# A change to a kernel

A Trainium2 kernel in raw Bass. Each change is traced through the code before it is run; then its result is given, and at the end why.

## The inputs

From the reference program:

~~~python
kernel_name = 'mk_xattn_ffn_d1_seqx_r4_e16d03'
~~~

The reference program's inputs, by name, type and shape:

~~~text
x: float32 [4, 512, 512]
ctx_2048: float32 [4, 512, 512]
L0_ffn_w_router: float32 [512, 128]
L0_ffn_w_gate: float32 [512, 2048]
L0_ffn_w_up: float32 [512, 2048]
L0_ffn_w_down: float32 [256, 512]
L0_ffn_amplitudes: float32 [128, 8, 2]
L0_ffn_expert_scale: float32 [128]
L0_ffn_shared_w_gate: float32 [512, 512]
L0_ffn_shared_w_up: float32 [512, 512]
L0_ffn_shared_w_down: float32 [512, 512]
~~~

## The kernel

This version passes the check below. Parts that the changes do not touch are left out, as marked.

~~~python
from contextlib import ExitStack
import concourse.bass as bass
from concourse import mybir
ALU = mybir.AluOpType
ACT = mybir.ActivationFunctionType
AX = mybir.AxisListType
F32 = mybir.dt.float32
F16 = mybir.dt.float16
BF16 = mybir.dt.bfloat16
U32 = mybir.dt.uint32
I32 = mybir.dt.int32
ABSMAX = bass.bass_isa.ReduceOp.absmax
# ... lines 13 to 31 left out
    def sync(self, back=0):
        self.eng.wait_ge(self.sem, self.base + (self.n - back))
    def end(self):
        assert self.n == self.per_tile, (self.n, self.per_tile)
def settle(eng, passed):
    eng.sem_inc(passed, 1)
def wait_at(eng, sem, value):
    if value > 0:
        eng.wait_ge(sem, value)
def build(nc, x, ctx, w_router, w_gate, w_up, w_down, amplitudes, expert_scale,
          s_gate, s_up, s_down, out):
    B, S, D = x.shape
    E = w_router.shape[1]
    I = w_down.shape[0]
    K = w_gate.shape[1] // I
    TOPK = 4
    KC = D // P
    NB = S // P
    TILES = B * NB
    CW = 512
    KPC = CW // I
    PAIRS = K // KPC
# ... lines 54 to 60 stand in the diff
    HK = KC // 2
    UNIT = HK * CW
    CHUNKS = 2 + 2 * (PAIRS + 1)
    DOWN = CHUNKS - 1
    GROUPS = [(0, 3)] + [(n, min(n + 2, CHUNKS)) for n in range(3, CHUNKS, 2)]
    assert IS == CW and D == CW and E == P and NB == 4 and KPC == 2 and KC == 4
    SLOT = {1: 0, 2: 1, 3: 2, 4: 3, 5: 5, 6: 6, 7: 4, 8: 0, 9: 1, 10: 2, DOWN: 3}
    ORDER = list(range(DOWN)) + [DOWN]
    LENT = {9: 5, 10: 6}
    def chunk(p):
        return 1 + 2 * (p + 1)
    def slot_before(n):
        return max([m for m in range(1, n) if SLOT[m] == SLOT[n]], default=None)
    def slot_uses(n):
        return len([m for m in range(1, n + 1) if SLOT[m] == SLOT[n]])
    x_t = x.rearrange("b s d -> (b s) d")
    ctx_t = ctx.rearrange("b s d -> (b s) d")
    out_t = out.rearrange("b s d -> (b s) d")
    with ExitStack() as stack:
        def sb(name, shape, dt=F32):
            return stack.enter_context(nc.sbuf_tensor(name, shape, dt))
        def sem(name):
# ... lines 83 to 113 left out
        ctx_qT = sb("ctx_qT", [P, B, KC, S], BF16)
        ctx_scale = sb("ctx_scale", [P, TILES, KC])
        stage = [sb(f"stage{i}", [P, KC * CW])[:] for i in range(3)]
        stage.append(ctx_qT[:, 1:B].rearrange("p b c n -> p (b c n)").bitcast(F32))
# ... lines 118 to 146 left out
        logit = sb("logit", [P, E])
# ... lines 148 to 153 left out
        before = sb("before", [P, E])
# ... lines 155 to 197 left out
        RING = len(ring)
# ... lines 199 to 236 left out
        logit_full, top_step, exp_done = sem("logit_full"), sem("top_step"), sem("exp_done")
# ... lines 238 to 249 left out
        t_made, t_hi_done, t_lo_done = sem("t_made"), sem("t_hi_done"), sem("t_lo_done")
        t_stored = [sem(f"t_stored{i}") for i in range(3)]
        ring_in = [sem(f"ring_in{i}") for i in range(RING)]
        p1_full, p2_full, p3_full = sem("p1_full"), sem("p2_full"), sem("p3_full")
        p4_full, p5_full, p6_full, p7_full = sem("p4_full"), sem("p5_full"), sem("p6_full"), sem("p7_full")
        seeded, s5_kept, sw_kept = sem("seeded"), sem("s5_kept"), sem("sw_kept")
        silu_a, silu_b = sem("silu_a"), sem("silu_b")
        up_a_sum, up_b_sum = sem("up_a_sum"), sem("up_b_sum")
        part_two = [sem("part_a"), sem("part_b")]
        mix_two = [sem("mix_a"), sem("mix_b")]
        sums_made, sums_hi_done, sums_lo_done = sem("sums_made"), sem("sums_hi_done"), sem("sums_lo_done")
        sumsT_in = [sem("sumsT_hi_in"), sem("sumsT_lo_in")]
        tail_hi, tailT_in = sem("tail_hi"), [sem("tailT_hi_in"), sem("tailT_lo_in")]
        CTX_LANE, CTX_MASKS, CTX_ROUNDS = 4, 2, 2
        STAT_STEPS, RSTD_STEPS, XQ_STEPS, X_ROUNDS, ATT_STEPS, LN_STEPS = 4, 2, 7, 2, 16, 4
        TOP_STEPS, HID_STEPS, MIX_STEPS, MIX_ACC = 10, 6, 6, 2 * PAIRS - 1
        W_STEPS = [9] + [7] * (len(GROUPS) - 1)
        W_BASE = [sum(W_STEPS[:g]) for g in range(len(GROUPS) + 1)]
        SUMS, T_MADE = 4, 4
        HI, LO = 0, 1
        def lanes():
            out = [("ctx", 0)] + [("w", g) for g in range(len(GROUPS))]
# ... lines 272 to 283 stand in the diff
                front = t + 1 < TILES
                out += [("coef", t)] + [("weight", t + 1)] * front
            return out
        def uses1():
            def lane(what, i):
                return [("flip_" + what, i), ("spread_" + what, i)]
            out = lane("ctx", 0) + [("x", 0)] + lane("w", 0) + lane("w", 1) + [("x", 1)]
            out += lane("w", 2) + lane("w", 3) + [("z", 1)]
            for t in range(1, TILES):
                if t == 1:
                    out += [("x", 2), ("flip_w", 4), ("spread_w", 4)] + lane("w", 5) + lane("ctx", 1)
                if ctx_lanes_in(t):
                    out += lane("ctx", ctx_lanes_in(t))
            return out
        USES = [uses0(), uses1()]
        TURNS = [[use for use in uses if use[0] in ("ctx", "x", "z")] for uses in USES]
        def turn_of(bank, kind, i):
            return TURNS[bank].index((kind, i))
        def use(t, p):
            if t < T0:
                return (PAIRS + 1) * t + (1 + p)
# ... lines 305 to 311 stand in the diff
        def zT_of(t, h):
            if t < T0:
                return zT[h][:, t % 2]
            far = (t - T0) // 2 % 2
            return ((zT[h][:, 0], zT_next[h]), (zT_far[h], zT[h][:, 1]))[far][t % 2]
        def wait_mixed(eng, t, n):
            if t < T0:
                wait_at(eng, mix_acc, MIX_ACC * t + n)
            else:
                wait_at(eng, mix_two[t % 2], MIX_ACC * ((t - T0) // 2) + n)
        def units():
            out = []
            for s in range(SUPERS):
                last = s == SUPERS - 1
                for g in range(QUADS):
                    q = QUADS * s + g
                    before = [(4, q - 1)] if g else []
                    out += before + [(5, q)] if last and g == QUADS - 1 else [(5, q)] + before
                    out += [(6, q), (7, q)]
                out += [(4, QUADS * s + QUADS - 1)]
            return out
        UNITS = units()
# ... lines 334 to 345 left out
        def wait_scale(eng, n):
            group = [first <= n < end for first, end in GROUPS].index(True)
# ... lines 348 to 374 left out
        def _(sp):
            def load_ctx(b, k):
                c = b * NB + k
                if b > 0:
                    wait_ctx_rounded(sp, c - NB)
                sp.dma_start(ctx_in[:, k, :], ctx_t[c * P:(c + 1) * P, :]).then_inc(ctx_loaded[k], 16)
# ... lines 381 to 424 left out
            def load_quad(q):
                if q == 0:
                    wait_ready(sp, 10)
                    wait_first_tile(sp, 10)
                else:
                    sp.wait_ge(t_lo_done, 4 * q)
                n = chunk(q - 1)
                src, col = ((s_gate, s_up), 0) if n <= 2 else ((w_gate, w_up), (n - 3) // 2 * CW)
                for i in range(2):
                    sp.dma_start(stage[i].rearrange("p (c w) -> p c w", c=KC),
                                 src[i][:, col:col + CW].rearrange("(c p) w -> p c w", p=P)).then_inc(t_in[i], 16)
            def store_unit(q, j):
                sp.wait_ge(t_lo_done, 4 * q + j + 1)
                sp.dma_start(t_units[4 * q + KINDS[j]], t_out[out_of(j)]).then_inc(t_stored[out_of(j)], 16)
            def load_unit(u):
# ... lines 440 to 444 left out
                else:
                    was, at = UNITS[u - RING]
                    sp.wait_ge(P_FULL[was], at + 1)
# ... lines 448 to 461 left out
            def turn_z(t):
# ... lines 463 to 466 left out
                if t > T0:
                    sp.wait_ge(ctx_round_pool, CTX_ROUNDS * (B * NB - 2))
                    for i in range(2):
                        sp.wait_ge(ctxT_in[i], 8 * NB * (B - 1))
# ... lines 471 to 481 left out
                    wait_ready(sp, DOWN)
                sp.wait_ge(ctx_round_pool, CTX_ROUNDS * (c - 1))
                sp.dma_start_transpose(ctx_qT[:, b, :, k * P:(k + 1) * P], ctx_q[:, c % 2, :]).then_inc(ctxT_in[c % 2], 16)
            def store(s):
                sp.wait_ge(down_read, s + 1)
                sp.dma_start(out_t[s * P:(s + 1) * P, :], y_out[:, s % 2, :]).then_inc(stored[s % 2], 16)
            load_ctx(0, 0)
            load_x(0)
            for k in range(1, NB):
                load_ctx(0, k)
            load_chunk(0)
            load_chunk(1)
            sp.dma_start(amp[:], amplitudes).then_inc(small_in, 16)
            sp.dma_start(escale[:], expert_scale.rearrange("(e o) -> e o", o=1)).then_inc(small_in, 16)
            load_chunk(2)
            load_x(1)
            for n in (3, 4, 5, 6):
                load_chunk(n)
            load_x(2)
            for n in (7, 8, 9, 10, DOWN):
                load_chunk(n)
# ... lines 503 to 539 stand in the diff
            turn_h(LEAD - 1)
            for u in range(RING):
                load_unit(u)
            store(LEAD - 1)
            turn_z(LEAD + 1)
            load_x(LEAD + 4)
            turn_z(LEAD + 2)
            turn_sums(0)
            for s in range(SUPERS):
                a, b, c, d, e, f = (T0 + 2 * s + i for i in (0, 1, 2, 3, -2, -1))
                front, ahead = c < TILES, c + 2 < TILES
                more = lambda *those: [load_unit(4 * QUADS * s + i + RING) for i in those
                                       if 4 * QUADS * s + i + RING < len(UNITS)]
                if s > 0:
                    turn_h(e)
                more(0, 1)
                turn_h(f)
                if front:
                    turn_x(c)
                more(2)
                if s > 0:
                    store(e)
                more(3)
                if front:
# ... lines 564 to 572 left out
                if not front:
                    turn_shared()
                more(7, 8, 9, 10)
                if front:
# ... lines 577 to 580 left out
                if front:
                    turn_z(d)
                more(14)
                if front:
# ... lines 585 to 593 left out
        def _(pool):
# ... lines 595 to 602 left out
            def round_ctx(c):
                k = c % NB
                ch = Chain(pool, ctx_round_pool, CTX_ROUNDS, c if c < 2 else c - 2)
                pool.wait_ge(ctx_mask, CTX_MASKS * (c + 1))
                ch.did(nc.gpsimd.tensor_tensor(ctx_in[:, k], ctx_in[:, k], ctx_m[:, k % 2], ALU.add))
                ch.sync()
                if c >= NB + 2:
                    pool.wait_ge(ctxT_in[c % 2], 16 * ((c - NB) // 2))
                elif c >= NB:
                    pool.wait_ge(turned0, turn_of(HI, "ctx", c - 2) + 1)
                ch.did(nc.gpsimd.tensor_tensor(ctx_q[:, k % 2], ctx_in[:, k], ctx_m[:, k % 2], ALU.subtract))
                ch.end()
# ... lines 615 to 636 left out
            def mix_parts(t, p, n=None):
                first = (n if n is not None else p) == 0
# ... lines 639 to 647 left out
                if first:
# ... lines 649 to 655 left out
            def make_unit(q, j):
                half = HK * CW
                gate, up = stage[0], stage[1]
                b11, b21, b12, b22 = gate[:, 0:half], gate[:, half:], up[:, 0:half], up[:, half:]
                for i in range(2):
                    pool.wait_ge(t_in[i], 16 * (q + 1))
                wait_at(pool, t_made, 4 * q + j)
                if j == 0:
                    nc.gpsimd.tensor_tensor(b11, b12, b11, ALU.subtract).then_inc(t_made, 1)
                elif j == 1:
                    nc.gpsimd.tensor_tensor(b12, b22, b12, ALU.subtract).then_inc(t_made, 1)
                elif j == 2:
                    nc.gpsimd.tensor_tensor(b22, b22, b11, ALU.subtract).then_inc(t_made, 1)
                else:
                    nc.gpsimd.tensor_tensor(b21, b21, b22, ALU.subtract).then_inc(t_made, 1)
            pool.wait_ge(made, 6)
            rstd_of(0)
            round_ctx(0)
            round_ctx(1)
            round_x(0)
            rstd_of(1)
            rstd2_of(0)
            round_x(1)
            rstd_of(2)
            rstd2_of(1)
            mix_parts(0, 0)
            round_x(2)
            mix_parts(0, 1)
            mix_parts(0, 2)
# ... lines 685 to 693 stand in the diff
                for c in early + late:
                    round_ctx(c)
# ... lines 696 to 704 stand in the diff
            rstd2_of(LEAD + 1)
            mix_parts(LEAD, 0)
            mix_parts(LEAD, 1)
            rstd2_of(LEAD + 2)
            mix_parts(LEAD, 2)
            rstd_of(LEAD + 3)
            for s in range(SUPERS):
                a, b, c, d, f = (T0 + 2 * s + i for i in (0, 1, 2, 3, -1))
                front, ahead = c < TILES, c + 2 < TILES
                mix_parts(f, 3)
                if front:
                    round_x(c)
                    rstd_of(d)
                    round_x(d)
                mix_parts(a, 0)
                mix_parts(b, 0)
                if front:
                    rstd2_of(c)
                mix_parts(a, 1)
                mix_parts(b, 1)
                if front:
# ... lines 726 to 736 left out
        def _(act):
# ... lines 738 to 744 left out
            def scale_ctx(c):
                k = c % NB
                act.wait_ge(ctx_lane, CTX_LANE * (c // NB + 1))
                for kc in range(KC):
                    part_k = ctx_in[:, k, kc * P:(kc + 1) * P]
                    ins = nc.scalar.activation(part_k, part_k, ACT.Copy, scale=ctx_mul[:, k, kc:kc + 1])
                ins.then_inc(ctx_scaled_act, 1)
# ... lines 752 to 772 left out
            def norm2(t):
# ... lines 774 to 778 left out
                if t > T0:
                    act.wait_ge(ctx_round_pool, CTX_ROUNDS * (B * NB - 2))
# ... lines 781 to 797 left out
            def exps(t):
                nc.scalar.preload_act_table(ACT.Exp)
                act.wait_ge(top_step, TOP_STEPS * t + 4)
                nc.scalar.activation(prob[:], logit[:], ACT.Exp, bias=neg_max[:], accum_out=prob_sum[:]
                                     ).then_inc(exp_done, 1)
                nc.scalar.preload_act_table(ACT.Silu)
            def keep_weight(t):
                act.wait_ge(weight_turned, t + 1)
                wait_at(act, coef_full, t)
                nc.scalar.copy(weightT[:], turn_ps[0][:, side]).then_inc(weightT_kept, 1)
# ... lines 808 to 851 left out
            def hi_unit(q, j):
                half, out = HK * CW, out_of(j)
                src = stage[(0, 1, 1, 0)[j]][:, (0, 0, half, half)[j]:][:, 0:half]
                n = chunk(q - 1)
                act.wait_ge(t_made, 4 * q + j + 1)
                wait_scale(act, n)
                if out == 2:
                    act.wait_ge(att_full, KC * NB)
                elif q == 0 and j < 2:
                    wait_ready(act, 10)
                wait_at(act, t_stored[out], 16 * (out_uses(out, q) + (j == 3)))
                nc.scalar.activation(t_out[out][:, 0:UNIT], src, ACT.Copy, scale=w_scale[:, n:n + 1]
                                     ).then_inc(t_hi_done, 1)
# ... lines 865 to 902 left out
            def sums_hi(s):
                act.wait_ge(sums_made, SUMS * (s + 1))
                act.wait_ge(ctx_round_pool, CTX_ROUNDS * (B * NB - 2))
                wait_at(act, sumsT_in[HI], 16 * s)
                nc.scalar.copy(sums16[HI], sums32).then_inc(sums_hi_done, 1)
            norm1(0)
            scale_ctx(2)
# ... lines 910 to 913 left out
            scale_ctx(3)
# ... lines 915 to 930 left out
            exps(0)
            split_w(3)
            sum_w(7)
            split_w(4)
            keep_weight(0)
            abs_shared(0)
            split_w(5)
            sum_w(8)
            silus(0, 0)
            norm1(2)
            norm2(1)
            split_w(6)
            split_w(7)
            keep_z(1)
            silus(0, 1)
            sum_w(9)
            silus(0, 2)
            sum_w(10)
            exps(1)
            split_w(8)
            silus(0, 3)
            for t in range(1, LEAD):
                early, late = ctx_turns(t)
# ... lines 954 to 998 stand in the diff
            h_hi(LEAD - 1)
            silus(LEAD, 0)
            abs_shared(LEAD)
            norm2(LEAD + 1)
            silus(LEAD, 1)
            silus(LEAD, 2)
            norm2(LEAD + 2)
            sums_hi(0)
            silus(LEAD, 3)
            exps(LEAD + 1)
            for s in range(SUPERS):
                a, b, c, d, f = (T0 + 2 * s + i for i in (0, 1, 2, 3, -1))
                front = c < TILES
                G = QUADS * s
                seed(G)
                keep_s5(G)
                if front:
# ... lines 1016 to 1026 stand in the diff
                keep_weight(b)
                silus_b(G)
                keep_sw(G + 1)
                abs_shared(b)
                silus_a(G + 1)
                if not front:
                    h_hi_shared()
                seed(G + 2)
                keep_s5(G + 2)
                silus_b(G + 1)
                keep_sw(G + 2)
                silus_a(G + 2)
                if front:
                    norm2(c)
                    seed(G + 3)
                    keep_s5(G + 3)
                    silus_b(G + 2)
# ... lines 1044 to 1053 stand in the diff
                    silus(a, 3)
                    silus_b(G + 2)
                    seed(G + 3)
                    keep_s5(G + 3)
                    keep_sw(G + 3)
                    silus_a(G + 3)
                    silus_b(G + 3)
                    h_hi(a)
                    silu_half(0)
                    silu_half(1)
            keep_h32()
        @block.tensor
        def _(pe):
            HI_LO = ((0, 0), (0, 1), (1, 0))
            def bank_free(bank, kind, i):
                at = USES[bank].index((kind, i))
                if at == 0:
                    return
                was, n = USES[bank][at - 1]
                if was == "weight":
                    pe.wait_ge(weightT_kept, n + 1)
                elif was == "coef":
# ... lines 1076 to 1096 left out
            def flip_w(g):
                first, end = GROUPS[g]
                pe.wait_ge(w_summed, end)
                bank_free(LO, "flip_w", g)
                nc.tensor.transpose(turn_ps[1][0:end - first, side], w_max[:, first:end], ident32[:]
                                    ).then_inc(lane_flipped, 1)
            def spread_w(g):
                first, end = GROUPS[g]
                n = end - first
# ... lines 1106 to 1124 left out
            def attend(t, kc):
# ... lines 1126 to 1223 left out
            def turn_weight(t):
                pe.wait_ge(top_step, TOP_STEPS * (t + 1) - 2)
                bank_free(HI, "weight", t)
                nc.tensor.transpose(turn_ps[0][:, side], weight[:], ident32[:]).then_inc(weight_turned, 1)
            def coefs(t):
                pe.wait_ge(weightT_kept, t + 1)
                bank_free(HI, "coef", t)
                if t == 0:
                    pe.wait_ge(mix_step, MIX_STEPS)
                nc.tensor.matmul(turn_ps[0][:, SIDE:SIDE + K], weightT[:], mix[:], start=True, stop=True
                                 ).then_inc(coef_full, 1)
            def down(t):
                if t == 0:
                    wait_ready(pe, DOWN)
                last_in = t + 2 if t < T0 or t % 2 else t + 3
                pe.wait_ge(att_step, ATT_STEPS * min(last_in, LAST) + 3 * NB)
                wait_at(pe, down_read, t)
                n = 0
                for a, w in HI_LO:
                    if w == 0:
                        pe.wait_ge(hT_in[a], 16 * (t + 1))
                    for hc in range(HC):
                        mm = nc.tensor.matmul(even_ps[:], hT[a][:, hc, :], wd[w][:, hc, :],
                                              start=(n == 0), stop=(n == 3 * HC - 1))
                        n += 1
                mm.then_inc(down_full, 1)
# ... lines 1250 to 1345 left out
            def p6(G):
                pe.wait_ge(seeded, G + 1)
                product((gate_ps, up_ps)[G % 2][1], G // QUADS, left_sum(2), unit(6, G), False, p6_full)
# ... lines 1349 to 1389 left out
            for kc in range(KC):
                attend(0, kc)
# ... lines 1392 to 1394 left out
            pair32(-1, {1: lambda: flip_w(1), 4: lambda: spread_w(1), 6: lambda: [turn_x(1), attend(1, 0)]})
            pair32(0, {2: lambda: [attend(1, 1), flip_w(2)], 4: lambda: spread_w(2), 5: lambda: attend(1, 2),
                       7: lambda: [turn_weight(0), attend(1, 3)]})
            pair32(1, {2: lambda: coefs(0), 5: lambda: flip_w(3), 7: lambda: spread_w(3)})
            pair32(2, {5: lambda: [turn_z(1, HI), turn_z(1, LO)]})
            pair32(3, {0: lambda: route(1)})
            for t in range(1, LEAD):
                s, u = t - 1, t + 1
                shared = {4: lambda: turn_weight(t)}
# ... lines 1404 to 1406 left out
                if t == 2:
                    shared[3] = lambda: down(0)
                shared[6] = lambda: attend(u, 0)
                shared[7] = lambda: attend(u, 1)
                pair(t, -1, shared)
                zero = {0: lambda: coefs(t), 2: lambda: attend(u, 2), 6: lambda: attend(u, 3)}
                if t == 1:
                    zero[0] = lambda: [spread_w(4), coefs(1)]
                    zero[4] = lambda: flip_w(5)
                if t == 2:
                    zero[0] = lambda: [coefs(2), flip_ctx(1)]
                    zero[5] = lambda: spread_ctx(1)
                pair(t, 0, zero)
                if t > 1:
                    down(s)
                pair(t, 1, {1: lambda: spread_w(5)} if t == 1 else {})
                third = {}
                second = {6: lambda: route(u)} if t > 1 else {}
                if t == 1:
                    third[1] = lambda: route(2)
                if ctx_lanes_in(t):
                    third[1] = lambda: flip_ctx(ctx_lanes_in(t))
                    third[5] = lambda: spread_ctx(ctx_lanes_in(t))
                pair(t, 2, second)
                pair(t, 3, third)
            c, d = T0, T0 + 1
            pair(LEAD, -1, {2: lambda: attend(c, 0), 3: lambda: attend(c, 1), 4: lambda: turn_weight(LEAD),
                            6: lambda: attend(c, 2), 7: lambda: attend(c, 3)})
            pair(LEAD, 0, {0: lambda: coefs(LEAD)})
            down(LEAD - 1)
            pair(LEAD, 1, {2: lambda: attend(d, 0), 3: lambda: attend(d, 1), 6: lambda: attend(d, 2), 7: lambda: attend(d, 3)})
            pair(LEAD, 2)
            pair(LEAD, 3, {4: lambda: route(c)})
            for s in range(SUPERS):
                a, b, c, d, e, f = (T0 + 2 * s + i for i in (0, 1, 2, 3, -2, -1))
                front = c < TILES
                G = QUADS * s
# ... lines 1444 to 1464 stand in the diff
                if front:
                    attend(c, 1)
                p3(G + 1)
                p7(G + 1)
                p1(G + 2)
                if front:
                    attend(c, 2)
                p5(G + 2)
                if front:
# ... lines 1474 to 1485 stand in the diff
                    attend(d, 2)
                    p5(G + 3)
                    attend(d, 3)
                    p4(G + 2)
                    p6(G + 3)
                    p2(G + 3)
                    p3(G + 3)
                    p7(G + 3)
                    plain(a, 0)
                    p4(G + 3)
                    route(c)
                    plain(a, 1)
                    plain(b, 0)
                    plain(b, 1)
                else:
                    shared_down()
                    plain(a, 0)
                    p4(G + 2)
                    plain(a, 1)
                    p1(G + 3)
                    p5(G + 3)
                    p6(G + 3)
# ... lines 1508 to 1514 left out
            down(LAST - 1)
# ... lines 1516 to 1518 left out
        def _(dve):
# ... lines 1520 to 1540 left out
            def scale_ctx(c):
                k = c % NB
                dve.wait_ge(ctx_lane, CTX_LANE * (c // NB + 1))
                c4 = lambda a: a.rearrange("p (c n) -> p c n", c=KC)
                nc.vector.tensor_tensor(c4(ctx_in[:, k]), c4(ctx_in[:, k]),
                                        ctx_mul[:, k].unsqueeze(2).to_broadcast([P, KC, P]), ALU.mult
                                        ).then_inc(ctx_scaled_dve, 1)
# ... lines 1548 to 1552 left out
            def mask_ctx(c):
                k = c % NB
                ch = Chain(dve, ctx_mask, CTX_MASKS, c)
                if c < 2:
                    dve.wait_ge(ctx_scaled_dve, c + 1)
                else:
                    dve.wait_ge(ctx_scaled_act, c - 1)
                if c >= 2:
                    wait_ctx_rounded(dve, c - 2)
                mask(ch, ctx_in[:, k], ctx_m[:, k % 2])
                ch.end()
            def round_ctx(c):
                k = c % NB
                ch = Chain(dve, ctx_round_dve, CTX_ROUNDS, c - 2)
                dve.wait_ge(ctx_mask, CTX_MASKS * (c + 1))
                ch.did(nc.vector.tensor_tensor(ctx_in[:, k], ctx_in[:, k], ctx_m[:, k % 2], ALU.add))
                ch.sync()
                dve.wait_ge(turned0, turn_of(HI, "ctx", c - 2) + 1)
                ch.did(nc.vector.tensor_tensor(ctx_q[:, k % 2], ctx_in[:, k], ctx_m[:, k % 2], ALU.subtract))
                ch.end()
# ... lines 1573 to 1603 left out
            def attention(t, *kcs):
                dve.wait_ge(xq_step, XQ_STEPS * t + 4)
                for kc in kcs:
                    ch = Chain(dve, att_step, ATT_STEPS, t)
                    ch.n = kc * NB
                    dve.wait_ge(att_full, KC * t + (kc + 1))
                    ps = (even_ps, odd_ps)[kc % 2]
                    for nb in range(NB):
                        cols = slice(nb * P, (nb + 1) * P)
                        prev = x_in[:, t % 2, cols] if kc == 0 else x2_of(t)[:, cols]
                        if kc > 0:
                            ch.sync(NB - 1)
                        ch.did(nc.vector.scalar_tensor_tensor(x2_of(t)[:, cols], ps[:, cols],
                                                              both_scale[:, t % 2, nb, kc:kc + 1], prev,
                                                              ALU.mult, ALU.add))
            def stats2(t):
                ch = Chain(dve, ln_step, LN_STEPS, t)
                dve.wait_ge(att_step, ATT_STEPS * (t + 1))
                ch.did(nc.vector.bn_stats(stat2[:], x2_of(t)))
                ch.sync()
                settle(dve, passed_dve)
                ch.did(nc.vector.bn_aggr(mv2[:], stat2[:]))
                ch.sync()
                ch.did(nc.vector.tensor_scalar(var2[:], mv2[:, 1:2], LN_EPS, LN_GAIN ** -2, ALU.add, ALU.mult))
                ch.did(nc.vector.tensor_scalar(neg_mean2[:], mv2[:, 0:1], -1.0, None, ALU.mult))
                ch.end()
            def z_lo(t):
                dve.wait_ge(y2_done, t + 1)
                dve.wait_ge(z_hi_done, t)
                if t >= 2:
                    wait_z_turned(dve, t - 1, LO)
                nc.vector.tensor_tensor(z[1][:], y2_of(t), z[0][:], ALU.subtract).then_inc(z_lo_done, 1)
            def largest(t):
# ... lines 1637 to 1654 left out
            def pick(ch, t):
                ch.sync()
                dve.wait_ge(exp_done, t + 1)
                ch.did(nc.vector.scalar_tensor_tensor(weight[:], picked[:], 1.0, prob[:],
                                                      ALU.mult, ALU.mult, accum_out=weight_sum[:]))
                ch.sync()
                ch.did(nc.vector.scalar_tensor_tensor(denom[:], prob_sum[:], TOP_EPS, weight_sum[:],
                                                      ALU.mult, ALU.add))
                ch.sync()
                ch.did(nc.vector.reciprocal(inv_denom[:], denom[:]))
                ch.end()
            def coefficients(t):
                dve.wait_ge(coef_full, t + 1)
                dve.wait_ge(top_step, TOP_STEPS * (t + 1))
                if t == 0:
                    nc.vector.tensor_scalar(coef[:, 0], turn_ps[0][:, SIDE:SIDE + K], inv_denom[:], 1.0 / LN_GAIN,
                                            ALU.mult, ALU.mult).then_inc(coef_done, 1)
                    return
                if t == 1:
                    dve.wait_ge(up_back_done, PAIRS)
                nc.vector.scalar_tensor_tensor(coef[:, t % 2], turn_ps[0][:, SIDE:SIDE + K], inv_denom[:], up_back[:],
                                               ALU.mult, ALU.mult).then_inc(coef_done, 1)
# ... lines 1677 to 1726 left out
            def finish(t):
                dve.wait_ge(down_full, t + 1)
                dve.wait_ge(out_scaled, t + 1)
                wait_at(dve, stored[t % 2], 16 * (t // 2))
                nc.vector.scalar_tensor_tensor(y_out[:, t % 2, :], even_ps[:], out_scale[:], x2_of(t),
                                               ALU.mult, ALU.add).then_inc(down_read, 1)
# ... lines 1733 to 1776 left out
            def lane_w(g):
                first, end = GROUPS[g]
                n = end - first
# ... lines 1780 to 1791 left out
            def scales_w(ch, g):
                first, end = GROUPS[g]
                ps = turn_ps[1][:, SIDE:SIDE + end - first]
                dve.wait_ge(lane_spread, LANES.index(("w", g)) + 1)
                back = 1.0 if first == DOWN else 1.0 / LN_GAIN
# ... lines 1797 to 1799 left out
                two = slice(max(first, 1), end)
                many = end - two.start
                ch.did(nc.vector.tensor_reduce(w_unit[:], ps[:, two.start - first:], AX.X, ALU.max))
# ... lines 1803 to 1829 left out
            def lo_unit(q, j):
                half, out = HK * CW, out_of(j)
                src = stage[(0, 1, 1, 0)[j]][:, (0, 0, half, half)[j]:][:, 0:half]
                n = chunk(q - 1)
                dve.wait_ge(t_hi_done, 4 * q + j + 1)
                wait_scale(dve, n)
                nc.vector.scalar_tensor_tensor(t_out[out][:, UNIT:2 * UNIT], src, w_scale[:, n:n + 1], t_out[out][:, 0:UNIT],
                                               ALU.mult, ALU.subtract).then_inc(t_lo_done, 1)
# ... lines 1838 to 1889 left out
            def part_a(G):
                g = G % QUADS
                late = G == QUADS * SUPERS - 1
                part_two_of(G, 0, s_w, 2 * g + 1 - 2 if late else max(2 * g - 3, 0))
# ... lines 1894 to 1916 left out
            scale_ctx(0)
            scale_ctx(1)
            mask_ctx(0)
            mask_ctx(1)
            quantise_x(0)
            mask_ctx(2)
            round_ctx(2)
            mask_ctx(3)
            round_ctx(3)
            stats(1)
            lane_chain = lane_w(0)
            attention(0, 0, 1, 2, 3)
            stats2(0)
# ... lines 1930 to 1935 left out
            top_chain = largest(0)
# ... lines 1937 to 1940 left out
            attention(1, 0)
            pick(top_chain, 0)
            attention(1, 1)
# ... lines 1944 to 1947 left out
            attention(1, 2)
            lo_w(3)
            attention(1, 3)
            stats2(1)
            coefficients(0)
# ... lines 1953 to 1958 left out
            z_lo(1)
# ... lines 1960 to 1963 left out
            top_chain = largest(1)
            combine(0, 2)
            pick(top_chain, 1)
            lo_w(8)
            for t in range(1, LEAD):
                s, u = t - 1, t + 1
                early, late = ctx_turns(t)
                b = ctx_lanes_in(t)
                if t == 1:
                    lane_chain = lane_w(4)
                combine(s, 3)
                if t <= 3:
                    attention(u, 0)
                hid_chain = scale_h(s)
                if t > 3:
                    attention(u, 0)
                if t == 1:
                    scales_w(lane_chain, 4)
                if t == 2:
                    ctx_chain = lane_ctx(1)
                if t <= 2:
                    attention(u, 1)
                split_h(hid_chain, s)
                if t == 1:
                    keep_up_back(3)
                if t > 2:
                    attention(u, 1)
# ... lines 1991 to 1998 stand in the diff
                    scales_w(lane_chain, 5)
                if t > 1:
                    stats(t + 2)
                if t == 2:
# ... lines 2003 to 2010 stand in the diff
                    z_lo(3)
                for c in early:
                    mask_ctx(c)
                if t > 1:
                    scale_out()
                    finish(s)
                if t != 2:
                    z_lo(u)
                if t == 1:
# ... lines 2020 to 2037 stand in the diff
                if b:
                    ctx_chain = lane_ctx(b)
                combine(t, 2)
                if b:
                    scales_ctx(ctx_chain, b)
                pick(top_chain, u)
                if t == 1:
                    scale_out()
                    finish(0)
                    for c in range(NB, 2 * NB):
                        max_ctx(c)
            stats(LEAD + 2)
            c, d = T0, T0 + 1
            combine(LEAD - 1, 3)
            attention(c, 0)
            hid_chain = scale_h(LEAD - 1)
            attention(c, 1)
            split_h(hid_chain, LEAD - 1)
            quantise_x(d)
            attention(c, 2)
            combine(LEAD, -1)
            attention(c, 3)
            stats2(c)
            coefficients(LEAD)
            combine(LEAD, 0)
            scale_out()
            finish(LEAD - 1)
            z_lo(c)
            attention(d, 0, 1)
            combine(LEAD, 1)
            attention(d, 2, 3)
            stats2(d)
            combine(LEAD, 2)
            z_lo(d)
            sums(0)
            sums_lo(0)
            top_chain = largest(c)
            pick(top_chain, c)
            stats(c + 2)
            for s in range(SUPERS):
                a, b, c, d, e, f = (T0 + 2 * s + i for i in (0, 1, 2, 3, -2, -1))
                front, ahead = c < TILES, c + 2 < TILES
                G = QUADS * s
                if s == 0:
                    combine(f, 3)
                else:
                    combine_last(f)
                    split_h(hid_chain, e)
                hid_chain = scale_h(f)
                top_chain = largest(b)
# ... lines 2088 to 2130 stand in the diff
                    z_lo(d)
# ... lines 2132 to 2140 stand in the diff
                        stats(c + 2)
                else:
                    part_b(G + 2)
                    add_shared()
                    combine_last(a)
                    add_up_a(G + 3)
                    part_a(G + 3)
                    add_up_b(G + 3)
                    hid_chain = scale_h(a)
                    scale_out()
                    part_b(G + 3)
                    split_h(hid_chain, a)
            part_half(0)
            part_half(1)
            keep_h32()
            finish(LAST - 1)
            finish_half(0)
            finish_half(1)
_INS = ["x", "ctx_2048", "L0_ffn_w_router", "L0_ffn_w_gate", "L0_ffn_w_up", "L0_ffn_w_down",
        "L0_ffn_amplitudes", "L0_ffn_expert_scale", "L0_ffn_shared_w_gate", "L0_ffn_shared_w_up",
        "L0_ffn_shared_w_down"]
def kernel(**inputs):
# ... lines 2163 to 2177 left out
~~~

## The check

Each version is built for the chip and then run in the instruction-level simulator with its race detector on. The run must end, and the outputs must be finite and agree with the reference within bounds. A version can fail by a data race, a semaphore race, a deadlock, NaN or inf, wrong values, a read of memory that it has not written, or a refusal by the build. The simulator fills memory that was never written with NaN and refuses most reads of bytes that still belong to an earlier tile. The race detector takes semaphore waits and drains, with what follows from them, as order. Queue order serves between TensorE's matmuls and transposes, except in the row-tile case below; on another engine it does not order a compute instruction's write after an earlier compute instruction's read, whatever the distance. It also counts as data races, when nothing orders them, two engines on one PSUM bank and 32-partition quadrant, reads included; two matmuls from different row tiles of one tiling mode into one bank and quadrant; and two Pool instructions in which different Q7 cores both read or both write the same 16 partitions, the cores being counted from each operand's start partition. A wait on an engine's compute instruction covers its earlier compute instructions. Most reads of SBUF or PSUM bytes last written under another tensor's name are refused, padding included.

## Change 1, to the kernel above

~~~diff
--- before.py
+++ after.py
@@ -54,7 +54,7 @@
     IS = s_gate.shape[1]
     HW = I + IS
     HC = HW // P
-    T0 = 8
+    T0 = 10
     LEAD = T0 - 1
     SUPERS = (TILES - T0) // 2
     QUADS = PAIRS
@@ -272,12 +272,17 @@
             return out + [("ctx", b) for b in range(1, B)]
         LANES = lanes()
         def ctx_turns(t):
-            if t % 2 or not 0 < t // 2 < B:
-                return [], []
-            c = t // 2 * NB
-            return [c, c + 1], [c + 2, c + 3]
+            if t == 2:
+                return [NB, NB + 1], [NB + 2, NB + 3]
+            for b, first in ((2, 5), (3, 7)):
+                if t in (first, first + 1):
+                    c = b * NB + 2 * (t - first)
+                    return [], [c, c + 1]
+            return [], []
         def ctx_lanes_in(t):
-            return (t + 1) // 2 if t in (3, 5) else 0
+            return {4: 2, 6: 3}.get(t, 0)
+        MAKE_LATE, MADE_LATE = {3: 0, 4: 1, 6: 2, 7: 3}, {4: 0, 5: 1, 7: 2, 8: 3}
+        MAKE_EARLY = {4: 0, 6: 1, 7: 2, 8: 3}
         def uses0():
             out = [("ctx", c) for c in range(NB)] + [("z", 0), ("weight", 0), ("coef", 0), ("z", 1), ("weight", 1)]
             for t in range(1, TILES):
@@ -305,7 +310,7 @@
             assert p == PAIRS - 1
             return (PAIRS + 1) * T0 + t - T0
         def x2_of(t):
-            at = t % 3 if t < T0 + 2 else (1, 3, 2, 0)[(t - T0 - 2) % 4]
+            at = t % 3 if t < T0 + 2 else (LEAD % 3, 3, T0 % 3, (T0 + 1) % 3)[(t - T0 - 2) % 4]
             return x2_d if at == 3 else x2[:, at, :]
         def y2_of(t):
             return y2_b if t > T0 and t % 2 else y2[:]
@@ -503,37 +508,42 @@
             wait_ready(sp, 7)
             wait_first_tile(sp, 7)
             for t in range(LEAD):
-                if t in (0, 3, 5):
+                if t in (0, 4):
                     for k in range(NB):
-                        load_ctx((t + 1) // 2 if t else 1, k)
+                        load_ctx((t or 2) // 2, k)
                 if t >= 1:
                     load_x(t + 2)
                     turn_h(t - 1)
-                if t >= 3:
-                    store_unit(t - 3, 0)
+                if t in MADE_LATE:
+                    store_unit(MADE_LATE[t], 0)
+                    store_unit(MADE_LATE[t], 1)
                 if t == 2:
                     store(0)
+                early, late = ctx_turns(t)
+                if t == 6 or t == 8:
+                    early, late = late[:1], late[1:]
+                if t in MAKE_EARLY:
+                    for j in (2, 3):
+                        store_unit(MAKE_EARLY[t], j)
+                    if MAKE_EARLY[t] + 1 < QUADS:
+                        load_quad(MAKE_EARLY[t] + 1)
                 if t >= 2:
                     store(t - 1)
-                early, late = ctx_turns(t)
                 if t == 2:
                     turn_z(3)
                 for c in early:
                     turn_ctx(c)
-                if t >= 3:
-                    store_unit(t - 3, 1)
                 if 2 <= t + 1 and t != 2:
                     turn_z(t + 1)
                 for c in late:
                     turn_ctx(c)
-                if t >= 3:
-                    store_unit(t - 3, 2)
+                if t == 6:
+                    for k in range(NB):
+                        load_ctx(3, k)
                 if t >= 1:
                     turn_x(t + 2)
-                if t >= 3:
-                    store_unit(t - 3, 3)
-                if 2 <= t < 2 + QUADS:
-                    load_quad(t - 2)
+                if t == 2:
+                    load_quad(0)
             load_x(LEAD + 2)
             turn_x(LEAD + 2)
             load_x(LEAD + 3)
@@ -685,9 +695,12 @@
             for t in range(1, LEAD):
                 early, late = ctx_turns(t)
                 mix_parts(t - 1, 3)
-                if t >= 3:
-                    make_unit(t - 3, 2)
-                    make_unit(t - 3, 3)
+                if t in MAKE_EARLY:
+                    make_unit(MAKE_EARLY[t], 2)
+                    make_unit(MAKE_EARLY[t], 3)
+                if t == 6 or t == 8:
+                    round_ctx(late[0])
+                    late = late[1:]
                 rstd2_of(t + 1)
                 mix_parts(t, 0)
                 rstd_of(t + 2)
@@ -696,9 +709,9 @@
                 mix_parts(t, 1)
                 round_x(t + 2)
                 mix_parts(t, 2)
-                if 2 <= t < 2 + QUADS:
-                    make_unit(t - 2, 0)
-                    make_unit(t - 2, 1)
+                if t in MAKE_LATE:
+                    make_unit(MAKE_LATE[t], 0)
+                    make_unit(MAKE_LATE[t], 1)
             rstd_of(LEAD + 2)
             mix_parts(LEAD - 1, 3)
             round_x(LEAD + 2)
@@ -954,45 +967,42 @@
                 if t == 1:
                     keep_x(2)
                 silus(t, -1)
+                if t in MADE_LATE:
+                    hi_unit(MADE_LATE[t], 0)
                 keep_weight(t)
                 if t == 1:
                     sum_w(DOWN)
-                if t >= 4:
-                    for c in early:
-                        scale_ctx(c)
                 h_hi(t - 1)
                 if t == 1:
                     split_w(9)
-                if t >= 3:
-                    hi_unit(t - 3, 0)
+                if t in MADE_LATE:
+                    hi_unit(MADE_LATE[t], 1)
                 silus(t, 0)
-                if t >= 3:
-                    hi_unit(t - 3, 1)
                 if t == 2:
                     norm2(3)
-                    for c in early:
+                    for c in early + late:
                         scale_ctx(c)
-                for c in late:
-                    scale_ctx(c)
+                if t in MAKE_EARLY:
+                    hi_unit(MAKE_EARLY[t], 2)
+                    hi_unit(MAKE_EARLY[t], 3)
                 if t == 1:
                     split_w(10)
                 abs_shared(t)
                 if t != 2:
                     norm2(t + 1)
-                if t >= 3:
-                    hi_unit(t - 3, 2)
                 if t == 1:
                     silus(1, 1)
                 norm1(t + 2)
                 if t > 1:
                     silus(t, 1)
-                if t >= 3:
-                    hi_unit(t - 3, 3)
                 if t == 1:
                     split_w(DOWN)
                 silus(t, 2)
                 exps(t + 1)
                 silus(t, 3)
+                if ctx_lanes_in(t):
+                    for c in range(ctx_lanes_in(t) * NB, ctx_lanes_in(t) * NB + NB):
+                        scale_ctx(c)
             norm1(LEAD + 2)
             silus(LEAD, -1)
             keep_weight(LEAD)
@@ -1016,11 +1026,13 @@
                     norm1(c)
                 keep_sw(G)
                 h_hi(f)
-                keep_weight(a)
+                if s > 0:
+                    exps(a)
                 silus_a(G)
                 exps(b)
                 abs_shared(a)
                 seed(G + 1)
+                keep_weight(a)
                 keep_s5(G + 1)
                 if front:
                     norm1(d)
@@ -1044,10 +1056,9 @@
                     keep_sw(G + 3)
                     silus_a(G + 3)
                     norm2(d)
-                    sums_hi(s + 1)
                     silus(a, 3)
                     silus_b(G + 3)
-                    exps(c)
+                    sums_hi(s + 1)
                     silus(b, 3)
                     h_hi(a)
                 else:
@@ -1444,21 +1455,21 @@
                 p1(G)
                 p5(G)
                 p6(G)
-                turn_weight(a)
                 route(b)
                 if s > 0:
                     down(e)
                 p2(G)
-                coefs(a)
                 p3(G)
                 p7(G)
                 p1(G + 1)
+                turn_weight(a)
                 p5(G + 1)
+                coefs(a)
+                down(f)
                 turn_weight(b)
-                down(f)
                 p4(G)
+                p6(G + 1)
                 coefs(b)
-                p6(G + 1)
                 if front:
                     attend(c, 0)
                 p2(G + 1)
@@ -1474,12 +1485,12 @@
                     attend(c, 3)
                 p4(G + 1)
                 p6(G + 2)
+                if front:
+                    attend(d, 0)
                 p2(G + 2)
                 if front:
-                    attend(d, 0)
+                    attend(d, 1)
                 p3(G + 2)
-                if front:
-                    attend(d, 1)
                 p7(G + 2)
                 if front:
                     p1(G + 3)
@@ -1991,8 +2002,12 @@
                 if t == 1:
                     lane_chain = lane_w(5)
                 combine(t, -1)
-                if t >= 3:
-                    lo_unit(t - 3, 0)
+                if t in MADE_LATE:
+                    lo_unit(MADE_LATE[t], 0)
+                    lo_unit(MADE_LATE[t], 1)
+                if t > 2:
+                    for c in late:
+                        mask_ctx(c)
                 attention(u, 2, 3)
                 stats2(u)
                 if t == 1:
@@ -2003,8 +2018,9 @@
                     scales_ctx(ctx_chain, 1)
                 coefficients(t)
                 combine(t, 0)
-                if t >= 3:
-                    lo_unit(t - 3, 1)
+                if t in MAKE_EARLY:
+                    lo_unit(MAKE_EARLY[t], 2)
+                    lo_unit(MAKE_EARLY[t], 3)
                 if t == 1:
                     lo_w(9)
                 if t == 2:
@@ -2020,18 +2036,15 @@
                     stats(3)
                     lo_w(10)
                     combine(1, 1)
-                if t >= 3:
-                    lo_unit(t - 3, 2)
-                for c in late:
-                    mask_ctx(c)
+                if t == 2:
+                    for c in late:
+                        mask_ctx(c)
                 quantise_x(t + 2)
                 if b:
                     for c in range(b * NB, (b + 1) * NB):
                         max_ctx(c)
                 if t > 1:
                     combine(t, 1)
-                if t >= 3:
-                    lo_unit(t - 3, 3)
                 if t == 1:
                     lo_w(DOWN)
                 top_chain = largest(u)
@@ -2088,43 +2101,48 @@
                 if front:
                     quantise_x(c)
                 split_h(hid_chain, f)
-                coefficients(a)
                 add_up_a(G)
                 part_a(G)
+                if s > 0:
+                    pick(first_chain, a)
                 add_up_b(G)
                 if front:
                     stats(d)
                 if s > 0:
                     finish(e)
                 scale_out(f)
+                coefficients(a)
                 pick(top_chain, b)
                 if front:
                     quantise_x(d)
+                finish(f)
                 part_b(G)
-                finish(f)
                 coefficients(b)
-                if not front:
+                if front:
+                    attention(c, 0, 1)
+                else:
                     shared_chain = scale_shared()
                 add_up_a(G + 1)
                 part_a(G + 1)
                 add_up_b(G + 1)
                 if front:
-                    attention(c, 0, 1)
+                    attention(c, 2)
                 else:
                     split_shared(shared_chain)
                 part_b(G + 1)
                 if front:
-                    attention(c, 2, 3)
+                    attention(c, 3)
                     stats2(c)
+                    attention(d, 0, 1)
                 add_up_a(G + 2)
                 part_a(G + 2)
                 add_up_b(G + 2)
                 if front:
-                    attention(d, 0, 1)
+                    attention(d, 2)
+                    z_lo(c)
+                    attention(d, 3)
+                    stats2(d)
                     part_b(G + 2)
-                    z_lo(c)
-                    attention(d, 2, 3)
-                    stats2(d)
                     add_up_a(G + 3)
                     part_a(G + 3)
                     add_up_b(G + 3)
@@ -2132,9 +2150,8 @@
                     sums(s + 1)
                     part_b(G + 3)
                     sums_lo(s + 1)
-                    top_chain = largest(c)
                     combine_last(a)
-                    pick(top_chain, c)
+                    first_chain = largest(c)
                     hid_chain = scale_h(a)
                     scale_out()
                     if ahead:
~~~

### Trace

1. Hunks in order.
   - `T0` goes from 8 to 10, so `LEAD` is 9. With `CHUNKS` = 12 from the `SLOT` table, `PAIRS = QUADS = 4`. With batches 0 to 3, `TILES` = 16 and `SUPERS` = 3.
   - `ctx_turns`, `ctx_lanes_in` and the `MAKE_*`/`MADE_LATE` tables reschedule `ctx_in`, `ctx_m`, `ctx_q` and the stage quads.
   - `x2_of` gets a new slot table.
   - SP: `load_ctx`, `store_unit`, `load_quad` and `turn_ctx` move.
   - Pool: `make_unit` and `round_ctx` move.
   - ACT lead: `hi_unit` and `scale_ctx` move. ACT super: `exps(a)`, `keep_weight(a)` and `sums_hi` move.
   - PE super: `turn_weight(a)`, `coefs(a)`, `down(f)`, `p6(G + 1)` and `attend(d, ...)` move.
   - DVE lead: `lo_unit` and `mask_ctx` move. DVE super: `coefficients(a)`, `finish(f)`, `attention`, `z_lo`, and the largest/pick pair of the first tile move.

2. Slots of `x2_of`. Tiles 10 and 11 take 1 and 2. The table is (9%3, 3, 10%3, 11%3) = (0, 3, 1, 2), so tiles 12 to 15 take 0, 3, 1, 2. Slot 0 last held tile 9. In s=0, `finish(f)` (f=9) precedes `attention(c, 0, 1)`. In s=1, `finish(e)` (10) and `finish(f)` (11) precede attention of 14 and 15. Each old tile is read before its slot is rewritten.

3. Quad production. At the end of t=2 SP issues `load_quad(0)`. Pool makes (0,0) and (0,1) at the end of t=3 and (0,2), (0,3) at t=4. ACT and DVE handle 0 and 1 at t=4, then 2 and 3 after `silus(4, 0)` and `combine(4, 0)`. SP stores all four and then issues `load_quad(1)`, whose wait is `t_lo_done` 4. Quad 1 has its late half at t=5 and its early half at t=6. Quad 2 is handled in t=7 and quad 3 in t=8. On all queues the order is ascending. Does SP at `store_unit(0, 3)` block what DVE needs? `turn_x(5)` and `turn_z(4)` were issued at t=3, and `turn_h(3)` precedes the store. No cycle shows in the printed lines.

4. Context batches. `load_ctx(2, k)` at t=4 waits for the rounding of 4..7, which is done at t=2. ACT scales 8..11 at the end of t=4, after DVE's `scales_ctx` of that trip. DVE masks 8 and 9 at t=5, and Pool rounds them. Mask 10 at t=6 waits for the round of 8. `round_ctx(10)` waits `ctxT_in[0]` ≥ 16*3 = 48, which is turns 4, 6, 8; turn 8 is issued at t=5. Batch 3 is loaded at t=6 after `turn_ctx(11)`. Its 14 and 15 fall in t=8, the last lead trip. The counts agree.

5. HI bank order. `uses0` lists coef t and then weight t+1. PE issues `turn_weight(a)`, `coefs(a)`, `turn_weight(b)`, `coefs(b)`. That fits the list, and ACT's `keep_weight(a)` before `keep_weight(b)` fits it too.

6. `coefficients(a)` now follows `part_a(G)`. Does `part_a(G)` need tile a's coefficients? `load_quad` picks `s_gate, s_up` for `n <= 2`, and chunk(-1) = 1. So G = 4s is the shared expert, and `part_a(G + 1)` is the first routed one. It comes after `coefficients(a)`. No early read is visible, though the body of `part_two_of` is left out.

7. `down(f)`: for f=9, `last_in` = 11, and attention of 11 finished in the prelude. For e=10, `last_in` = 13, which is attended in s=0. These waits can be met. The moves of `attend(d, ...)` against `p2` and `p3` depend on waits that are left out.

8. First tile's routing chain on DVE. `pick(ch, t)` does three counted steps: weight, denom, reciprocal. It then calls `ch.end()`, which asserts `self.n == self.per_tile`. `TOP_STEPS` is 10, so `largest(t)` counts 7. `turn_weight` agrees: its wait `TOP_STEPS * (t + 1) - 2` is step 8, the weight. `exps` waits for step 4 of the tile's ten. So one semaphore, `top_step`, serves both halves with base 10t.

9. The old code ended a super with `top_chain = largest(c)`, `combine_last(a)`, `pick(top_chain, c)`, so the ten steps closed. The new one ends with `combine_last(a)`, `first_chain = largest(c)` and no pick. Where is the pick? The next super has `if s > 0: pick(first_chain, a)` after `part_a(G)`. What lies between? Among the unchanged lines at the head of the super are `hid_chain = scale_h(f)` and `top_chain = largest(b)`. They precede `quantise_x(c)`, `split_h(hid_chain, f)`, `add_up_a(G)`, `part_a(G)` and the pick. So `largest(b)` runs with tile a's chain still open.

10. Numbers. s=0: `pick` of tile 10 is in the prelude and `pick(top_chain, b)` for tile 11 is in the body, so `top_step` = 120. At the end of s=0, `largest(12)` brings it to 127. In s=1, a=12 and b=13. `largest(13)` has base 130. Its first step brings 128. A `ch.sync()` after it runs `self.eng.wait_ge(self.sem, self.base + (self.n - back))`, which is 131. The three missing increments come only from `pick(first_chain, 12)`, later on the same in-order DVE queue. The wait can never be met. s=0 does not show this, since tile 10 is picked before the loop.

11. Could `largest` be free of such a wait? Its body is left out. It must derive a maximum and a pick mask from `logit` in dependent steps. The Trainium skill's page on VectorE says the DRAIN does not make a same-engine read after write safe, so these steps need semaphore waits. The chain's waits stay short by three at every step, so only a `back` of 3 or more everywhere would pass. Even then `picked[:]`, a single name, would hold tile 13's mask when `pick(12)` reads it.

12. A companion hazard: ACT's `exps(a)` now sits after `h_hi(f)` in s=1 and reads `logit[:]`, a single buffer. `largest(13)` may rewrite it. Formerly `pick`'s `wait_ge(exp_done, t + 1)` ordered the two. Whether `largest` waits on `exp_done` itself is in lines left out, so this race is possible and not proven.

13. Weighing. The context, quad, slot and bank schedules close as far as printed. The open chain holds on every schedule: DVE stops in `largest(13)`, and PE and ACT then wait on DVE. A race on `logit` ranks second, because it depends on unseen lines. The forecast is a hang in the second super.

Verdict before the run: it deadlocks (chance of passing: 5 in 100).

### Result

The version failed with a data race.

~~~text
RaceCondition: Single-core race (core 0)
WRITE(logit) without proper synchronization with prior op READ(logit) which is Activation instruction #289, but this WRITE is only synchronized with Activation instructions through #283.
Prior Instruction I-1907 : ACT Activation wait:S[top_step]>=124 out=[dt.float32@prob_set:[[128, 128], [1, 128]], dt.float32@prob_sum_set:[[1, 128], [1, 1]]] in=[dt.float32@logit_set:[[128, 128], [1, 128]], dt.float32@neg_max_set:[[1, 128], [1, 1]], 1, 0] func=ActivationFunctionType.Exp  update:S[exp_done]++1
Current Instruction I-7416 : DVE TensorScalarPtr wait:S[logit_full]>=14 out=[dt.float32@logit_set:[[128, 128], [1, 128]]] in=[dt.float32@odd_set:[[512, 128], [1, 128]], dt.float32@w_back_set:[[12, 128], [1, 1]]] op0=AluOpType.mult reverse0=False op1=AluOpType.bypass reverse1=False apply_transpose=False is_tensor_scalar_addr=False is_scalar_tensor_tensor=False is_tensor_tensor_scan=False negate_second_output=False  update:S[top_step]++1
~~~

## Trying a fix

Steps 9 and 12: 124 is `exps(12)`, reading `logit`; `logit_full` 14 is `largest(13)`, overwriting it before `pick(first_chain, 12)` waits for `exp_done`. A repair must put `largest(b)` after that pick, yet before `coefficients(a)`, because `exps(b)` precedes `keep_weight(a)`.

~~~diff
--- before.py
+++ after.py
@@ -2098,5 +2098,4 @@
                     split_h(hid_chain, e)
                 hid_chain = scale_h(f)
-                top_chain = largest(b)
                 if front:
                     quantise_x(c)
@@ -2106,4 +2105,5 @@
                 if s > 0:
                     pick(first_chain, a)
+                top_chain = largest(b)
                 add_up_b(G)
                 if front:
~~~

The pick of tile 12 now waits for `exp_done` 13 and brings `top_step` to 130 before tile 13 rewrites `logit`, so the race and the open chain of step 10 both close. `exps(b)` stands after `silus_a(G)`, so `part_a(G)` need not wait for it. The risk is a left-out wait between `route(b)` and `part_a(G)`, or a later fault in the second super that the race hid. Chance of passing: 77 in 100.

The patched version passed the check.

The run confirms that `largest(b)` placed after `pick(first_chain, a)` clears both the race and any stop in that chain, though it was not run on a chip. The patch cures the fault. It gives up `largest(b)` ahead of `add_up_a(G)` and `part_a(G)`, in the first super too. Closing the tile at the end of the super, with `exps` back there as well, would take back that part of the change.

## Why change 1 failed

The checker's rule decides: a write on one engine needs order, from semaphore waits or drains and what follows from them, after another engine's earlier read of the same buffer. Before the change, the tile's pick stood near the end of the super, ahead of the next `largest`, and its wait for `exp_done` supplied that order. A chip could be harmed too: the Trainium skill's architecture page says that engines run in parallel and synchronize only through semaphores, so one tile's exponentials could read the next tile's logits (not run).

The trace in hindsight. Step 13 went wrong. It ranked the hang first and the race second, and the verdict followed it. Step 12 had the exact pair, but left it open whether `largest` waits on `exp_done` itself.

Steps 10 and 11 place the stuck wait after the chain's first step. `exps` reads `logit` and `neg_max` after step 4, and the maximum is likely derived from `logit`, so the buffer is written ahead of any dependent sync. The failing write is the one that waits for `logit_full`, and the race is met there, before the hang.

The hang is a likely second fault, with base 130 and three increments missing; the failing run stopped before it could show. The patched version does not have it, since the pick brings `top_step` to 130 before `largest(13)`. That order also removes the overwrite of `picked` named in step 11.

To carry over. When a change leaves a semaphore-counted chain open across a loop edge, check which wait inside the deferred part guarded the next tile's first write to a single shared buffer. Where a hang and a race share a cause, place the first write against the first impossible wait before ranking them.
